# Flow control of the record scatters on the GPSIMD queue: lane numbering, landing waits and the release of record spans

A Trainium2 kernel in raw Bass, reviewed for correctness before it was run.

## The reference

~~~python
import numpy as np
import jax
import jax.numpy as jnp
def _softmax(x, axis=-1):
    return jax.nn.softmax(x, axis=axis)
def _gelu(x):
    return jax.nn.gelu(x, approximate=True)
def _silu(x):
    return jax.nn.silu(x)
def _sigmoid(x):
    return jax.nn.sigmoid(x)
def _layernorm(x, axis=-1, eps=1e-05):
    m = jnp.mean(x, axis=axis, keepdims=True)
    v = jnp.var(x, axis=axis, keepdims=True)
    return (x - m) / jnp.sqrt(v + eps)
def _scatter_add(tgt, idx, src, axis=0):
    return tgt.at[idx].add(src)
def _segment_sum(src, seg, n):
    return jax.ops.segment_sum(src, seg, n)
kernel_name = 'mk_gnn_resnorm_d4_gnn_r8_49c298'
def setup_inputs(seed: int=0):
    np.random.seed(seed)
    _w = jnp.asarray
    def _rec_inputs():
        import jax
        import jax.numpy as jnp
        _gk = jax.random.key(seed)
        x = -0.0005121 + 1.001 * jax.random.normal(jax.random.fold_in(_gk, 1), (12500, 32), jnp.float32)
        _s = jax.random.randint(jax.random.fold_in(_gk, 2), (200000,), 0, 12500, jnp.int32)
        _d = jax.random.randint(jax.random.fold_in(_gk, 3), (200000,), 0, 12500, jnp.int32)
        _loop = jnp.arange(12500, dtype=jnp.int32)
        src = jnp.concatenate([_s, _d, _loop])
        dst = jnp.concatenate([_d, _s, _loop])
        _o = jnp.argsort(dst, stable=True)
        src = src[_o]
        dst = dst[_o]
        edge_attr_32 = -8.16379e-05 + 0.999858 * jax.random.normal(jax.random.fold_in(_gk, 12), (412500, 32), jnp.float32)
        edge_weight = jax.random.uniform(jax.random.fold_in(_gk, 14), (412500,), jnp.float32, 0.0, 1)
        return (x, src, dst, edge_attr_32, edge_weight)
    x, src, dst, edge_attr_32, edge_weight = _rec_inputs()
    def _L0_gnn_setup():
        import jax, jax.numpy as jnp
        import numpy as np
        N_NODES = 12500
        N_EDGES = 200000
        D_FEAT = 32
        key = jax.random.key(seed)
        k1, k2, k3 = jax.random.split(key, 3)
        features = jax.random.normal(k1, (N_NODES, D_FEAT), dtype=jnp.float32)
        src = jax.random.randint(k2, (N_EDGES,), 0, N_NODES, dtype=jnp.int64)
        dst = jax.random.randint(k3, (N_EDGES,), 0, N_NODES, dtype=jnp.int64)
        return {'features': features, 'src': src, 'dst': dst}
    _L0_gnn_all = _L0_gnn_setup()
    _L0_gnn_in = {k: v for k, v in _L0_gnn_all.items() if k in ()}
    del _L0_gnn_all
    def _L1_gnn_setup():
        import jax, jax.numpy as jnp
        import numpy as np
        N_NODES = 12500
        N_EDGES = 400000
        D = 32
        N_LAYERS = 5
        def _gine_layer(x, edge_attr, src, dst, eps_l, W1_l, b1_l, W2_l, b2_l, n_nodes):
            msg = jax.nn.relu(x[src] + edge_attr)
            agg = jax.ops.segment_sum(msg, dst, num_segments=n_nodes)
            h = (1.0 + eps_l) * x + agg
            h = jax.nn.relu(h @ W1_l.T + b1_l)
            return h @ W2_l.T + b2_l
        key = jax.random.key(seed)
        ks = jax.random.split(key, 8)
        x = jax.random.normal(ks[0], (N_NODES, D), dtype=jnp.float32)
        edge_attr = jax.random.normal(ks[1], (N_EDGES, D), dtype=jnp.float32)
        edge_index = jax.random.randint(ks[2], (2, N_EDGES), 0, N_NODES, dtype=jnp.int64)
        eps = jnp.zeros((N_LAYERS,), dtype=jnp.float32)
        scale = 1.0 / np.sqrt(D)
        W1 = jax.random.normal(ks[3], (N_LAYERS, D, D), dtype=jnp.float32) * scale
        b1 = jax.random.normal(ks[4], (N_LAYERS, D), dtype=jnp.float32) * scale
        W2 = jax.random.normal(ks[5], (N_LAYERS, D, D), dtype=jnp.float32) * scale
        b2 = jax.random.normal(ks[6], (N_LAYERS, D), dtype=jnp.float32) * scale
        return {'x': x, 'edge_attr': edge_attr, 'eps': eps, 'W1': W1, 'b1': b1, 'W2': W2, 'b2': b2, 'edge_index': edge_index}
    _L1_gnn_all = _L1_gnn_setup()
    _L1_gnn_in = {k: v for k, v in _L1_gnn_all.items() if k in ('eps', 'W1', 'b1', 'W2', 'b2')}
    del _L1_gnn_all
    def _L2_gnn_setup():
        import jax, jax.numpy as jnp
        import numpy as np
        N_NODES = 12500
        N_EDGES = 200000
        F_IN = 32
        F_OUT = 32
        key = jax.random.key(seed)
        kx, kr, kc, kv, kw = jax.random.split(key, 5)
        x = jax.random.normal(kx, (N_NODES, F_IN), dtype=jnp.float32)
        rows = jnp.sort(jax.random.randint(kr, (N_EDGES,), 0, N_NODES, dtype=jnp.int64))
        cols = jax.random.randint(kc, (N_EDGES,), 0, N_NODES, dtype=jnp.int64)
        vals = jax.random.uniform(kv, (N_EDGES,), dtype=jnp.float32)
        weight = jax.random.normal(kw, (F_IN, F_OUT), dtype=jnp.float32) / np.sqrt(F_IN)
        return {'x': x, 'rows': rows, 'cols': cols, 'vals': vals, 'weight': weight}
    _L2_gnn_all = _L2_gnn_setup()
    _L2_gnn_in = {k: v for k, v in _L2_gnn_all.items() if k in ('weight',)}
    del _L2_gnn_all
    def _L3_gnn_setup():
        import jax, jax.numpy as jnp
        import numpy as np
        N_NODES = 12500
        N_EDGES = 250000
        C = 32
        key = jax.random.key(seed)
        k1, k2, k3, k4 = jax.random.split(key, 4)
        x = jax.random.normal(k1, (N_NODES, C), dtype=jnp.float32)
        edge_index = jax.random.randint(k2, (2, N_EDGES), 0, N_NODES, dtype=jnp.int64)
        initrange = 0.1
        w_src = jax.random.uniform(k3, (C,), dtype=jnp.float32, minval=-initrange, maxval=initrange)
        w_tgt = jax.random.uniform(k4, (C,), dtype=jnp.float32, minval=-initrange, maxval=initrange)
        gate_bias = jnp.zeros((1,), dtype=jnp.float32)
        return {'x': x, 'edge_index': edge_index, 'w_src': w_src, 'w_tgt': w_tgt, 'gate_bias': gate_bias}
    _L3_gnn_all = _L3_gnn_setup()
    _L3_gnn_in = {k: v for k, v in _L3_gnn_all.items() if k in ('w_src', 'w_tgt', 'gate_bias')}
    del _L3_gnn_all
    return {'x': x, 'src': src, 'dst': dst, 'edge_attr_32': edge_attr_32, 'edge_weight': edge_weight, 'L1_gnn_eps': _L1_gnn_in['eps'], 'L1_gnn_W1': _L1_gnn_in['W1'], 'L1_gnn_b1': _L1_gnn_in['b1'], 'L1_gnn_W2': _L1_gnn_in['W2'], 'L1_gnn_b2': _L1_gnn_in['b2'], 'L2_gnn_weight': _L2_gnn_in['weight'], 'L3_gnn_w_src': _L3_gnn_in['w_src'], 'L3_gnn_w_tgt': _L3_gnn_in['w_tgt'], 'L3_gnn_gate_bias': _L3_gnn_in['gate_bias']}
def reference(x, src, dst, edge_attr_32, edge_weight, L1_gnn_eps, L1_gnn_W1, L1_gnn_b1, L1_gnn_W2, L1_gnn_b2, L2_gnn_weight, L3_gnn_w_src, L3_gnn_w_tgt, L3_gnn_gate_bias):
    import jax
    import jax.numpy as jnp
    def _L0_gnn_ref(features, src, dst):
        import jax, jax.numpy as jnp
        import numpy as np
        N_NODES = 12500
        N_EDGES = 200000
        D_FEAT = 32
        messages = features[src]
        h = jax.ops.segment_sum(messages, dst, num_segments=N_NODES)
        return h
    def _L1_gnn_ref(x, edge_attr, eps, W1, b1, W2, b2, edge_index):
        import jax, jax.numpy as jnp
        import numpy as np
        N_NODES = 12500
        N_EDGES = 400000
        D = 32
        N_LAYERS = 5
        def _gine_layer(x, edge_attr, src, dst, eps_l, W1_l, b1_l, W2_l, b2_l, n_nodes):
            msg = jax.nn.relu(x[src] + edge_attr)
            agg = jax.ops.segment_sum(msg, dst, num_segments=n_nodes)
            h = (1.0 + eps_l) * x + agg
            h = jax.nn.relu(h @ W1_l.T + b1_l)
            return h @ W2_l.T + b2_l
        src = edge_index[0]
        dst = edge_index[1]
        n_nodes = x.shape[0]
        out = x
        for l in range(N_LAYERS):
            out = jax.nn.relu(_gine_layer(x, edge_attr, src, dst, eps[l], W1[l], b1[l], W2[l], b2[l], n_nodes))
        return out
    def _L2_gnn_ref(x, rows, cols, vals, weight):
        import jax, jax.numpy as jnp
        import numpy as np
        N_NODES = 12500
        N_EDGES = 200000
        F_IN = 32
        F_OUT = 32
        gathered = x[cols] * vals[:, None]
        z = jax.ops.segment_sum(gathered, rows, num_segments=x.shape[0])
        return z @ weight
    def _L3_gnn_ref(x, edge_index, w_src, w_tgt, gate_bias):
        import jax, jax.numpy as jnp
        import numpy as np
        N_NODES = 12500
        N_EDGES = 250000
        C = 32
        N = x.shape[0]
        src = edge_index[0]
        dst = edge_index[1]
        ones = jnp.ones(src.shape[0], dtype=x.dtype)
        deg = jax.ops.segment_sum(ones, src, num_segments=N)
        deg_inv_sqrt = jnp.where(deg > 0, deg ** (-0.5), 0.0)
        norm = deg_inv_sqrt[src] * deg_inv_sqrt[dst]
        x_j = x[src]
        x_i = x[dst]
        gate = jax.nn.sigmoid(x_j @ w_src + x_i @ w_tgt + gate_bias[0])
        msg = (norm * gate)[:, None] * x_j
        out = jax.ops.segment_sum(msg, dst, num_segments=N)
        return out
    edge_index = jnp.stack([src, dst])
    x = _layernorm(x + _L0_gnn_ref(x, src, dst), axis=-1)
    x = _layernorm(x + _L1_gnn_ref(x, edge_attr_32, L1_gnn_eps, L1_gnn_W1, L1_gnn_b1, L1_gnn_W2, L1_gnn_b2, edge_index), axis=-1)
    x = _layernorm(x + _L2_gnn_ref(x, src, dst, edge_weight, L2_gnn_weight), axis=-1)
    x = _layernorm(x + _L3_gnn_ref(x, edge_index, L3_gnn_w_src, L3_gnn_w_tgt, L3_gnn_gate_bias), axis=-1)
    return x
_drawn_inputs = setup_inputs
def setup_inputs(seed=0):
    import zlib
    import numpy as np
    out = dict(_drawn_inputs(seed))
    spreads = {'L1_gnn_eps': (0.0, 0.8)}
    factors = {'L1_gnn_b1': 8.0, 'L1_gnn_b2': 2.786, 'L3_gnn_w_src': 8.0, 'L3_gnn_w_tgt': 8.0}
    for name, (base, spread) in spreads.items():
        noise = np.random.default_rng([zlib.crc32(name.encode()), seed]).standard_normal(out[name].shape)
        drawn = base * np.exp(spread * noise) if base else spread * noise
        out[name] = jnp.asarray(drawn.astype(out[name].dtype))
    for name, factor in factors.items():
        out[name] = (out[name] * factor).astype(out[name].dtype)
    return out
~~~

## The kernel before

This version passed the check below.

Parts that the change does not touch are left out, as marked.

~~~python
from contextlib import ExitStack
import concourse.bass as bass
from concourse import mybir
F32 = mybir.dt.float32
BF16 = mybir.dt.bfloat16
F8 = mybir.dt.float8e4
I32 = mybir.dt.int32
I16 = mybir.dt.int16
ALU = mybir.AluOpType
ACT = mybir.ActivationFunctionType
X = mybir.AxisListType.X
P = 128
D = 32
G = 62
EC = P * G
HB = 98
NP = HB * P
BG = 14
BPC = HB // BG
SBG = 10
SBPC = -(-HB // SBG)
ROWS = P * HB
WIDE = 3 * 32 + 1
REC = D + 1
WIN = 256
YA = D + 1
BANK = 512
EPS = 1e-5
TILE = 125
QUAD = 4
FILLS = 16
LANES = 8
SPANS = ((0, 16), (16, 32), (32, 48), (48, 62))
BATCH = 8
WHOLE = (P - 1) // 16 * 16
RING = 4
FOUND = 5
HALF = SBG // 2
LEAD = 3
class Chunk:
    def __init__(self, turn, slot):
        self.turn, self.slot = turn, slot
        self.number = 2 * turn + slot
class Block:
    layout = (BPC, BG)
    def __init__(self, turn, place):
        self.turn, self.place = turn, place
        self.per_chunk, self.n = self.layout
        self.per_turn = 2 * self.per_chunk
        self.number = self.per_turn * turn + place
        self.chunk = 2 * turn + place // self.per_chunk
        self.par = place // self.per_chunk
        self.b = place % self.per_chunk
        self.slot = place % 2
        self.third = self.number % 3
        self.fourth = place % RING
        self.h0 = self.n * self.b
        self.n = min(self.n, HB - self.h0)
        self.hs = slice(self.h0, self.h0 + self.n)
        self.across = slice(self.h0 * P, (self.h0 + self.n) * P)
    def ahead(self, k):
        past, place = divmod(self.place + k, self.per_turn)
        return type(self)(self.turn + past, place)
class PassBlock(Block):
    def __init__(self, b, chunk, count):
        self.b, self.chunk, self.count = b, chunk, count
        self.number = count * b + chunk
        self.h0 = BG * b
class SourceBlock(Block):
    layout = (SBPC, SBG)
def build_program(nc, x, src, dst, edge_attr, edge_weight, eps, w1, b1, w2, b2, w_lin, w_src, w_tgt,
                  gate_bias, out):
    N = x.shape[0]
    E = src.shape[0]
    L = eps.shape[0]
    NCH = -(-E // EC)
    TURNS = NCH // 2
    BLOCKS = NCH * BPC
    SBLOCKS = NCH * SBPC
    FULL = (NCH - 1) * EC
    LAST_P = (E - FULL) // G
    LAST_G = (E - FULL) % G
    NT = NP + 2 * P
    QUADS = E // (QUAD * TILE)
    TILES = QUAD * QUADS
    REST = N - (P - 1) * HB
    assert NCH % 2 == 0 and x.shape[1] == D and 0 < REST <= HB
    assert 96 <= LAST_P < P - 1 and LAST_G > 0 and E % (QUAD * TILE) == 0
    slot_dram = [nc.dram_tensor(f"slot_table{c}", (ROWS + EC, REC), F32, kind="Internal").ap() for c in range(NCH)]
    row_dram = nc.dram_tensor("row_table", (NCH, 2, HB, P), BF16, kind="Internal").ap()
    near_dram = nc.dram_tensor("source_marks", (NCH, P, HB * P // 2), BF16, kind="Internal").ap()
    far_dram = nc.dram_tensor("target_marks", (NCH, BPC, P, BG * P), BF16, kind="Internal").ap()
    w_dram = nc.dram_tensor("slot_weight", (NCH, P, HB), F32, kind="Internal").ap()
    x2p_dram = nc.dram_tensor("x2_parts", (NT, 3 * D), BF16, kind="Internal").ap()
    bp_dram = nc.dram_tensor("target_parts", (NT, 4), BF16, kind="Internal").ap()
    t_dram = nc.dram_tensor("node_table", (NT, D), F32, kind="Internal").ap()
    y_dram = nc.dram_tensor("gated_table", (NT, D + 2), F32, kind="Internal").ap()
    z_dram = nc.dram_tensor("sum_table", (NT, REC), F32, kind="Internal").ap()
    with ExitStack() as ctx:
        def sb(name, shape, dt=F32, scope=ctx):
            return scope.enter_context(nc.sbuf_tensor(name, shape, dt))
        def sem(name):
            return ctx.enter_context(nc.semaphore(name))
        banks = ctx.enter_context(nc.psum_tensor("banks", [P, 8, BANK], F32))
# ... lines 105 to 121 left out
        idx_now = sb("idx_now", [P, 2, G], I32, early)
        recs = sb("recs", [P, 2, G, REC], F32, early)
        w_now = sb("w_now", [P, 2, G], F32, early)
        sort = ExitStack()
# ... lines 126 to 241 left out
        class GeneralRoom:
            def __init__(self, words):
                at = [0]
                def take(n, dt=F32):
                    at[0] += n
                    piece = words[0:TILE, at[0] - n:at[0]]
                    return piece if dt is F32 else piece.bitcast(dt)
                self.ends = take(2 * QUAD, I32).rearrange("p (a j) -> p a j", a=2)
                self.attr = take(QUAD * D).rearrange("p (j f) -> p j f", f=D)
# ... lines 251 to 265 left out
        def far(bank, first, n):
            return banks[:, bank, first:first + n].bitcast(BF16).rearrange("p (h t) -> p h t", t=2)
        words_of = lambda tile: tile[:, :, :].rearrange("p h t -> p (h t)").bitcast(F32)
        far_d = far(5, 0, WIN)
# ... lines 270 to 284 left out
        slots_zeroed = [sem(f"slots_zeroed{s}") for s in (0, 1)]
        scattered = [sem(f"scattered{k}") for k in range(LANES)]
        staged, spent = sem("staged"), sem("spent")
        worst_made, worst_summed, flagged = sem("worst_made"), sem("worst_summed"), sem("flagged")
        hot_t_made = [sem(f"hot_t_made{q}") for q in range(4)]
        hot_d_made = [sem(f"hot_d_made{q}") for q in range(4)]
        gathered = [sem(f"gathered{q}") for q in range(4)]
        taken = [sem(f"taken{q}") for q in range(4)]
        first_made = sem("first_made")
        rest_made = {q: sem(f"rest_made{q}") for q in (1, 2, 3)}
        msg_made = {q: sem(f"msg_made{q}") for q in (1, 2, 3)}
        summed = [sem(f"summed{q}") for q in range(4)]
        added = {q: sem(f"added{q}") for q in (0, 1, 3)}
        near_kept, near_out = sem("near_kept"), [sem(f"near_out{s}") for s in (0, 1)]
        far_kept, far_out = sem("far_kept"), [sem(f"far_out{s}") for s in (0, 1)]
        lo_in = [sem(f"lo_in{r}") for r in range(SBPC)]
        rec_back = [sem(f"rec_back{r}") for r in range(BPC)]
        dl_in = [sem(f"dl_in{r}") for r in range(BPC)]
        w_copied, w_out = sem("w_copied"), [sem(f"w_out{s}") for s in (0, 1)]
        chunk_in = [[sem(f"chunk_in{q}_{s}") for s in (0, 1)] for q in range(2)]
        logits_made, gated = sem("logits_made"), sem("gated")
        nodes_zeroed, sums_cleared = sem("nodes_zeroed"), sem("sums_cleared")
        win_in = chunk_in[0] + [sem(f"win_in{r}") for r in range(2, RING)]
        weights_in, pass_kept = sem("weights_in"), hot_t_made[3]
        turned = {q: sem(f"turned{q}") for q in (0, 1, 3)}
        params_cleared = {q: sem(f"params_cleared{q}") for q in (1, 2)}
        params_in = {q: sem(f"params_in{q}") for q in (1, 2)}
        tabled = sem("tabled")
        inner_made = {q: sem(f"inner_made{q}") for q in (1, 2)}
        inner_turned = {q: sem(f"inner_turned{q}") for q in (1, 2)}
        inner_copied = {q: sem(f"inner_copied{q}") for q in (1, 2)}
        hidden, rectified = sem("hidden"), sem("rectified")
        projected = {q: sem(f"projected{q}") for q in (1, 2)}
        evacuated = {q: sem(f"evacuated{q}") for q in (1, 2)}
        centred = [sem(f"centred{q}") for q in range(4)]
        rooted = [sem(f"rooted{q}") for q in range(4)]
        ready = [sem(f"ready{q}") for q in range(4)]
        stored = [sem(f"stored{q}") for q in range(4)]
        deg_made, deg_rooted = sem("deg_made"), sem("deg_rooted")
        ends_in, extra_in = lo_in[0:4], lo_in[4]
        rows_got = [[hot_t_made[j] for j in range(QUAD)], [hot_d_made[j] for j in range(QUAD)]]
        ends_got = rec_back[0:QUAD]
        tile_out = [dl_in[0:QUAD], [taken[j] for j in range(QUAD)]]
        keys_made, keys_turned = lo_in[5:7]
        same_made, tile_sum, totals_made = rec_back[4:7]
        tiles_done, z_zeroed, z_back = dl_in[4:7]
        gate_in, gate_out = chunk_in[0]
        quads_done = chunk_in[1][0]
        gen_ready = w_copied
        before_used, parts_made, passed = sem("before_used"), sem("parts_made"), sem("passed")
        def tables_zeroed(j):
            return 16 + 16 * min(BATCH * (j + 1), NCH - 2)
        def landed(k, chunks, more=0):
            return 16 * (chunks * len(range(k, G, LANES)) + more)
        def wait_scattered(eng, chunks):
            for k in range(LANES):
                eng.wait_ge(scattered[k], landed(k, chunks))
        def wait_alone(eng, semaphore, value):
            eng.wait_ge(semaphore, value)
            eng.sem_inc(passed, 1)
        def chunks(eng, first=0):
            with eng.Fori(first, TURNS - 1) as i:
                for slot in (0, 1):
                    yield Chunk(i, slot), False
            for slot in (0, 1):
                yield Chunk(TURNS - 1, slot), slot == 1
        def sweep(eng):
            with eng.Fori(0, TURNS - 1) as i:
                for place in range(14):
                    yield Block(i, place), 14
            for place in range(14):
                yield Block(TURNS - 1, place), 13 - place
        def source_sweep(eng):
            with eng.Fori(0, TURNS - 1) as i:
                for place in range(2 * SBPC):
                    yield SourceBlock(i, place), 2 * SBPC
            for place in range(2 * SBPC):
                yield SourceBlock(TURNS - 1, place), 2 * SBPC - 1 - place
        def straight():
            for n in range(BLOCKS):
                yield Block(n // 14, n % 14), BLOCKS - 1 - n
        def by_pass():
            for n in range(BLOCKS):
                yield nth(n), BLOCKS - 1 - n
        def nth(n):
            return PassBlock(n // NCH, n % NCH, NCH)
        def window_base(eng, entry):
            reg = eng.alloc_register(nc.get_next_instruction_name() + "_base")
            eng.load([reg], windows[0:1, bass.ds(entry, 1)])
            return eng.snap(reg, donate=True, min_val=0, max_val=NP)
        def fast_or_general(eng, fast, general):
            eng.wait_ge(flagged, 1)
            irregular = eng.value_load(flag[0:1, 0:1], min_val=0, max_val=1)
            with eng.If(irregular < 1):
                fast()
            with eng.Else():
                general()
        def node_view(table, cols):
            return table[0:NP, cols].rearrange("(l h) f -> l h f", h=HB)
        row = lambda v: v.rearrange("(a n) -> a n", a=1)
        last_layer = L - 1
        general_tables = (x, t_dram[0:N, :], t_dram[0:N, :], y_dram[0:N, :])
        block = ctx.enter_context(nc.Block())
        @block.sync
        def _(sp):
# ... lines 390 to 405 left out
            def load_recs(c):
                for k, (first, end) in enumerate(SPANS):
                    if c.turn and end < G:
                        sp.wait_ge(spent, (len(SPANS) - 1) * (c.number - 2) + k + 1)
                    elif c.turn:
                        wait_scattered(sp, c.number - 1)
                    sp.dma_start(recs[:, c.slot, first:end, 0:D],
                                 edge_attr[bass.ds(c.number * EC, EC), :].rearrange(
                                     "(p g) f -> p g f", g=G)[:, first:end, :]).then_inc(recs_in[c.slot], 16)
                sp.dma_start(w_now[:, c.slot, :],
                             edge_weight[bass.ds(c.number * EC, EC)].rearrange("(p g) -> p g", g=G)
                             ).then_inc(recs_in[c.slot], 16)
            def load_last_recs(c):
                mid_row = FULL + LAST_P * G
                sp.dma_start(recs[0:LAST_P, c.slot, :, 0:D],
                             edge_attr[FULL:mid_row, :].rearrange("(p g) f -> p g f", g=G)
                             ).then_inc(recs_in[c.slot], 16)
                sp.dma_start(recs[LAST_P:LAST_P + 1, c.slot, 0:LAST_G, 0:D],
                             edge_attr[mid_row:E, :].rearrange("(p g) f -> p g f", p=1)
                             ).then_inc(recs_in[c.slot], 16)
# ... lines 426 to 477 left out
            def store_out():
                sp.wait_ge(ready[3], 1)
                for first, end in ((0, WHOLE), (WHOLE, P - 1)):
                    sp.dma_start(out[first * HB:end * HB, :].rearrange("(l h) f -> l h f", h=HB), xs[first:end, :, :]
                                 ).then_inc(stored[3], 16)
                sp.dma_start(out[(P - 1) * HB:N, :].rearrange("(l h) f -> l h f", h=REST), xs[P - 1:P, 0:REST, :]
# ... lines 484 to 512 left out
            def fast():
# ... lines 514 to 546 left out
                for blk, more in sweep(sp):
                    if blk.b == 1 and more >= BPC - 1:
                        sp.wait_ge(taken[3], blk.number)
                        load_chunk(blk.chunk + 1, 1 - blk.par)
# ... lines 551 to 555 left out
            def load_tiles(layer):
                if layer == 0:
                    sp.sem_inc(quads_done, 1)
                with sp.Fori(0, QUADS) as t:
                    sp.wait_ge(quads_done, t + (QUADS * layer + 1))
# ... lines 561 to 570 left out
                    sp.dma_start(z_dram.rearrange("(p a) q -> p a q", p=P),
                                 zeros[:, 0:REC].unsqueeze(1).to_broadcast([P, NT // P, REC])).then_inc(z_zeroed, 16)
                    load_tiles(layer)
                    sp.wait_ge(tiles_done, layer + 1)
                    sp.dma_start(rooms[layer].hs, node_view(z_dram, slice(0, D))).then_inc(z_back, 16)
                    if layer == 2:
                        with nc.allow_non_contiguous_dma(reason="one word per node"):
                            sp.dma_start(deg[:, :].unsqueeze(2), node_view(z_dram, slice(D, D + 1))
                                         ).then_inc(z_back, 16)
                    load_params(layer)
                    if layer < 3:
                        sp.wait_ge(ready[layer], 1)
                    if layer < 2:
                        sp.dma_start(node_view(t_dram, slice(0, D)), xs[:, :, :]).then_inc(stored[layer], 16)
                        sp.wait_ge(stored[layer], 16)
                    if layer == 2:
                        sp.dma_start(node_view(y_dram, slice(0, D)), room23.hs).then_inc(stored[2], 16)
                        with nc.allow_non_contiguous_dma(reason="one word per node"):
                            sp.dma_start(node_view(y_dram, slice(D, D + 1)), room23.a.unsqueeze(2)
                                         ).then_inc(stored[2], 16)
                            sp.dma_start(node_view(y_dram, slice(D + 1, D + 2)), room23.b.unsqueeze(2)
                                         ).then_inc(stored[2], 16)
                        sp.wait_ge(stored[2], 48)
                store_out()
            fast_or_general(sp, fast, general)
        @block.gpsimd
        def _(pool):
            pool.memset(ident[:, :], 0.0).then_inc(made, 1)
            pool.memset(ones[:, :], 1.0).then_inc(made, 1)
            pool.memset(below[:, :], 1.0).then_inc(made, 1)
            pool.wait_ge(made, 3)
            pool.affine_select(out=ident[:, :], in_=ident[:, :], compare_op=ALU.not_equal, fill=1.0,
                               base=0, pattern=[[-1, P]], channel_multiplier=1).then_inc(numbered, 1)
            pool.affine_select(out=below[:, :], in_=below[:, :], compare_op=ALU.is_gt, fill=0.0,
                               base=0, pattern=[[1, P]], channel_multiplier=-1).then_inc(numbered, 1)
            for tile, pattern, base, mult in (
                    (part_col[:, 0:1], [[0, 1]], 0, 1), (part_col[:, 1:2], [[0, 1]], 1, 1),
                    (part_col[:, 2:3], [[0, 1]], 1 + P, 1), (iota_h[:, :, :], [[1, HB], [0, 2]], 0, 0),
                    (iota_r[:, :, :], [[1, P], [0, 2]], 0, 0), (iota_d[:, :, :], [[1, WIN], [0, 2]], 1, 0), (edge_no[:, :], [[1, G]], 0, G)):
                pool.iota(tile, pattern=pattern, base=base, channel_multiplier=mult,
                          allow_small_or_imprecise_dtypes=True).then_inc(numbered, 1)
            pool.memset(earlier[:, :, :], 1.0).then_inc(made, 1)
            pool.wait_ge(made, 4)
            pool.affine_select(out=earlier[:, :, :], in_=earlier[:, :, :], compare_op=ALU.is_gt, fill=0.0,
                               base=0, pattern=[[1, G], [0, P]], channel_multiplier=-1).then_inc(numbered, 1)
            def wait_run(c, g):
                for lane in range(LANES):
                    pool.wait_ge(scattered[lane], landed(lane, c.number, len(range(lane, g, LANES))))
            def scatter_chunk(c, loads):
                pool.wait_ge(ranked, c.number + 1)
                pool.wait_ge(recs_in[c.slot], 16 * (len(SPANS) + 1) * c.turn + 16 * loads)
                if c.turn == 0:
                    pool.wait_ge(slots_zeroed[c.slot], 16)
                else:
                    pool.wait_ge(slots_zeroed[0], tables_zeroed((c.number - 2) // BATCH))
                pool.tensor_copy(idx_now[:, c.slot, :], idx[:, c.number, :]).then_inc(staged, 1)
                pool.tensor_copy(recs[:, c.slot, :, D], w_now[:, c.slot, :]).then_inc(staged, 1)
                pool.wait_ge(staged, 2 * c.number + 2)
                for g in range(G):
                    lane = g % LANES
                    if g and lane == 0:
                        wait_run(c, g)
                    if g in (16, 32, 48):
                        pool.sem_inc(spent, 1)
                    pool.indirect_dma_start(
                        out=slot_dram[c.number], out_offset=bass.IndirectOffsetOnAxis(ap=idx_now[:, c.slot, g:g + 1], axis=0),
                        in_=recs[:, c.slot, g, :], in_offset=None).then_inc(scattered[lane], 16)
                wait_run(c, G)
            for number in range(NCH):
                scatter_chunk(Chunk(number // 2, number % 2), 4 if number == NCH - 1 else len(SPANS) + 1)
            wait_scattered(pool, NCH)
            def make_last(q, at, ring):
                for n in range(BLOCKS):
                    pool.wait_ge(rest_made[q], n + 1)
                    pool.tensor_tensor(msg3[:, n % ring, :, at + D:at + 2 * D], msg3[:, n % ring, :, at:at + D],
                                       top3[:, n % ring, :, at:at + D], ALU.subtract).then_inc(msg_made[q], 1)
            def fast():
                make_last(2, D + 1, RING)
                for slot in (0, 1):
                    pool.wait_ge(far_out[slot], 16 + 16 * (BLOCKS // 2))
                pool.wait_ge(deg_made, 1)
                pool.memset(agg3[:, :], 0.0).then_inc(sums_cleared, 1)
                make_last(3, D, 3)
            def general():
                pool.affine_select(out=gen.lower, in_=ones[0:TILE, 0:TILE], compare_op=ALU.is_gt, fill=0.0,
                                   base=0, pattern=[[-1, TILE]], channel_multiplier=1).then_inc(gen_ready, 1)
                pool.iota(gen.dump, pattern=[[0, 1]], base=NP, channel_multiplier=1,
                          allow_small_or_imprecise_dtypes=True).then_inc(gen_ready, 1)
                for layer in range(4):
                    table = general_tables[layer]
                    cols = table.shape[1]
                    half, past = layer // 2, 16 * QUADS * (layer % 2)
                    if layer:
                        pool.wait_ge(stored[layer - 1], 48 if layer == 3 else 16)
                    pool.wait_ge(z_zeroed, 16 * (layer + 1))
                    with pool.Fori(0, QUADS) as t:
                        wait_alone(pool, ends_in[layer], 32 * t + 32)
                        for j in range(QUAD):
                            near = 1 if layer == 2 else 0
                            pool.indirect_dma_start(
                                out=gen.got[:, 0:cols], out_offset=None, in_=table,
                                in_offset=bass.IndirectOffsetOnAxis(ap=gen.ends[:, near, j:j + 1], axis=0)
                            ).then_inc(rows_got[half][j], 16)
                            if layer == 3:
                                pool.indirect_dma_start(
                                    out=gen.got2[:, 0:cols], out_offset=None, in_=table,
                                    in_offset=bass.IndirectOffsetOnAxis(ap=gen.ends[:, 1, j:j + 1], axis=0)
                                ).then_inc(ends_got[j], 16)
                            wait_alone(pool, totals_made, QUAD * t + (TILES * layer + j + 1))
                            pool.indirect_dma_start(
                                out=z_dram, out_offset=bass.IndirectOffsetOnAxis(ap=gen.target, axis=0),
                                in_=gen.totals, in_offset=None, compute_op=ALU.add).then_inc(tile_out[half][j], 16)
                            wait_alone(pool, tile_out[half][j], 16 * t + (past + 16))
                        pool.sem_inc(quads_done, 1)
                    pool.sem_inc(tiles_done, 1)
            fast_or_general(pool, fast, general)
        across = lambda v: v.unsqueeze(2).to_broadcast([P, HB, D])
        along = lambda v: v.unsqueeze(1).to_broadcast([P, HB, D])
        @block.vector
        def _(dve):
# ... lines 691 to 711 left out
            dve.drain()
            v.tensor_scalar(under[:, :, :], rest[:, :, :], 0.0, None, ALU.is_lt)
            dve.wait_ge(lows_turned, 1)
            v.tensor_reduce(base_col[:, 0:1], banks[0:NCH, 6, 0:P], X, ALU.min)
            v.tensor_reduce(base_col[:, 1:2], banks[0:NCH, 6, P:2 * P], X, ALU.max)
            dve.drain()
            v.scalar_tensor_tensor(out=hi[:, :, :], in0=under[:, :, :], scalar=float(HB), in1=rest[:, :, :],
                                   op0=ALU.mult, op1=ALU.add)
            v.tensor_scalar(base_wide[:, :], ones[0:NCH, :], base_col[:, 0:1], None, ALU.mult)
            v.tensor_tensor(spread[:, :], base_col[:, 1:2], base_col[:, 0:1], ALU.subtract)
            dve.wait_ge(numbered, 9)
            v.tensor_copy(banks[:, 7, 0:HB], words_of(iota_h))
            v.tensor_copy(banks[:, 7, HB:HB + P], words_of(iota_r))
            dve.drain().then_inc(base_made, 1)
            dve.sem_inc(before_used, 2)
            pairs = lambda tile, c: tile[:, bass.ds(c.number, 1), :].rearrange("p c (a t) -> p (c a) t", t=2)
            by_h = lambda t: t.unsqueeze(2).to_broadcast([P, 31, HB, 2])
# ... lines 729 to 736 left out
            v.tensor_tensor(stack[:, :], ident[:, 0:D], ident[:, D:2 * D], ALU.add)
            v.tensor_scalar(spread[:, :], spread[:, :], WIN - 0.5, None, ALU.is_ge)
            dve.drain()
            v.tensor_tensor(stack[:, :], stack[:, :], ident[:, 2 * D:3 * D], ALU.add)
# ... lines 741 to 749 left out
            def rank_chunk(c):
# ... lines 751 to 753 left out
                v.tensor_copy(far_words(1), pairs(dl, c).rearrange("p a t -> p (a t)").bitcast(F32))
                for first, end in ((0, 10), (10, 20), (20, 31)):
                    v.tensor_tensor(mine[:, first:end], mine[:, first:end], hot_h[:, c.slot, first:end], ALU.mult)
                    dve.drain()
                dve.wait_ge(moved_done, c.number + 1)
# ... lines 759 to 782 left out
                dve.drain().then_inc(moved_made, 1)
            for c, last in chunks(dve):
                if not last:
                    make_hot_h(Chunk(c.turn + c.slot, 1 - c.slot))
                rank_chunk(c)
            v.tensor_reduce(worst[:, 0:1], most[:, :], X, ALU.max)
            dve.drain()
            v.tensor_scalar(worst[:, 0:1], worst[:, 0:1], P - 0.5, None, ALU.is_ge)
            dve.drain().then_inc(worst_made, 1)
            dve.wait_ge(worst_summed, 1)
            v.tensor_scalar(flag[:, 0:1], banks[0:1, 7, BANK - 1:BANK], 1.0, None, ALU.min)
            dve.drain().then_inc(flagged, 1)
            def split(parts_of, rest):
# ... lines 796 to 801 left out
            def nodes(layer, sums, fast):
                room = rooms[layer]
                if layer == 1:
# ... lines 805 to 807 left out
                    v.tensor_copy(room.wt.rearrange("f a g -> f (a g)"), banks[:, 7, 0:2 * P]).then_inc(tabled, 1)
                    v.tensor_scalar(room.scale, room.scale, 1.0, None, ALU.add)
                    if fast:
                        dve.wait_ge(turned[1], 1)
# ... lines 812 to 815 left out
                    for g, blocks in enumerate(groups):
                        dve.wait_ge(projected[1], g + 1)
                        n = len(blocks)
                        v.tensor_tensor(room.hs[:, blocks[0]:blocks[0] + n, :],
                                        room.b2_all.unsqueeze(1).to_broadcast([P, n, D]),
# ... lines 821 to 825 left out
                if layer == 2:
                    v.memset(room.wt, 0.0).then_inc(params_cleared[2], 1)
                    v.tensor_scalar(stat[:, :], deg[:, :], 1.0, None, ALU.min)
                    v.tensor_scalar(dis[:, :], deg[:, :], 1.0, None, ALU.max)
                    dve.drain().then_inc(deg_made, 1)
                    dve.sem_inc(inner_made[2], 1)
                    dve.wait_ge(deg_rooted, 1)
                    v.reciprocal(dis[:, :], dis[:, :])
                    dve.drain()
                    v.tensor_tensor(dis[:, :], dis[:, :], stat[:, :], ALU.mult)
                    for g, blocks in enumerate(groups):
                        dve.wait_ge(projected[2], g + 1)
                        rows = xs[:, blocks[0]:blocks[-1] + 1, :]
                        v.tensor_tensor(rows, rows, banks[:, 4 + g % 4, 0:len(blocks) * D].rearrange(
                            "p (b f) -> p b f", f=D), ALU.add).then_inc(evacuated[2], 1)
                if layer == 3:
# ... lines 842 to 852 left out
                dve.drain()
                v.tensor_scalar(stat[:, :], stat[:, :], 1.0 / D, None, ALU.mult)
                dve.drain()
                v.tensor_tensor(xs[:, :, :], xs[:, :, :], across(stat[:, :]), ALU.subtract)
# ... lines 857 to 864 left out
                dve.drain()
                if layer < 2 and fast:
                    v.tensor_copy(room.hs, xs[:, :, :])
                    if layer == 0:
# ... lines 869 to 871 left out
                if layer == 2:
# ... lines 873 to 881 left out
                    dve.drain()
                    v.tensor_scalar(room.b, room.b, room.bias, None, ALU.add)
                    dve.drain()
                    if fast:
# ... lines 886 to 909 left out
            def make_hot_td(blk):
# ... lines 911 to 914 left out
                for k in (0, 1):
                    v.tensor_scalar(hot_td[:, blk.number % RING, k, :], dl_bc[:, room_of(blk)], part_col[:, 1 + k:2 + k],
                                    None, ALU.is_equal).then_inc(hot_t_made[2], 1)
            def add_sums(q, table, before_chunk, par, seen):
                dve.wait_ge(summed[q], seen)
# ... lines 920 to 923 left out
            def start_sweep(q):
                if q != 2:
                    dve.sem_inc(added[q], 1)
            def sum_sources():
                start_sweep(0)
# ... lines 929 to 977 left out
            def sum_targets():
                v.memset(msg3[:, :, :, D], 1.0)
                dve.sem_inc(taken[2], RING - 1)
                dve.wait_ge(weights_in, 16)
                def take(blk):
# ... lines 983 to 1019 left out
                for blk, more in by_pass():
# ... lines 1021 to 1026 left out
                    make_hot_s(blk)
                    if blk.b and blk.chunk == 3:
                        keep_pass(blk.b - 1)
                keep_pass(BPC - 1)
# ... lines 1031 to 1034 left out
            def sum_gated():
                start_sweep(3)
                dve.wait_ge(sums_cleared, 1)
                def found(blk):
                    return banks[:, blk.third, 0:BG * 36].rearrange("p (g f) -> p g f", f=36)
                def make_logits(blk):
                    dve.wait_ge(gathered[3], blk.number + 3)
# ... lines 1042 to 1089 left out
            def general():
# ... lines 1091 to 1097 left out
                for layer in range(4):
                    half, past = layer // 2, 16 * QUADS * (layer % 2)
                    key = 0 if layer == 2 else 1
                    with dve.Fori(0, QUADS) as t:
                        for j in range(QUAD):
# ... lines 1103 to 1108 left out
                            dve.drain()
                            v.tensor_scalar(gen.wide, ones[0:TILE, 0:TILE], gen.key, None, ALU.mult)
                            dve.drain().then_inc(keys_made, 1)
                            dve.wait_ge(keys_turned, number + 1)
                            v.tensor_scalar(gen.same, banks[0:TILE, 0, 0:TILE], gen.key, None, ALU.is_equal)
                            dve.drain()
                            v.tensor_tensor(gen.wide, gen.same, gen.lower, ALU.mult)
# ... lines 1116 to 1125 left out
                            if layer == 1:
                                v.tensor_tensor(gen.got[:, 0:D], gen.got[:, 0:D], gen.attr[:, j, :], ALU.add)
                                dve.drain()
                                v.tensor_scalar(gen.msg[:, 0:D], gen.got[:, 0:D], 0.0, None, ALU.max)
                            if layer == 2:
                                v.tensor_scalar(gen.msg[:, 0:D], gen.got[:, 0:D], gen.weight[:, j:j + 1], None,
                                                ALU.mult)
                            if layer == 3:
# ... lines 1134 to 1136 left out
                                dve.wait_ge(gate_out, QUAD * t + (j + 1))
                                v.tensor_scalar(gen.msg[:, 0:D], gen.got[:, 0:D], gen.logit, None, ALU.mult)
                            dve.drain().then_inc(same_made, 1)
                            dve.wait_ge(tile_sum, number + 1)
# ... lines 1141 to 1147 left out
        def _(act):
# ... lines 1149 to 1156 left out
            for p in range(LAST_P + 1, P):
                act.dma_start(dst_n[p:p + 1, NCH - 1, :], row(dst[E - G:E])).then_inc(dst_in, 16)
            act.sem_inc(rows_copied, 1)
            act.sem_inc(prefix_copied, 4)
            for slot in (0, 1):
                act.sem_inc(rows_out[slot], 16)
                act.sem_inc(w_out[slot], 16)
                act.sem_inc(far_out[slot], 16)
                act.sem_inc(near_out[slot], 16)
            act.sem_inc(near_kept, RING)
            act.sem_inc(taken[0], 1)
            act.sem_inc(far_kept, 4)
            def copy_prefixes(c):
                act.wait_ge(grouped, c.number + 1)
# ... lines 1171 to 1189 left out
            copy_prefixes(Chunk(0, 0))
            for c, last in chunks(act):
                if not last:
                    copy_prefixes(Chunk(c.turn + c.slot, 1 - c.slot))
# ... lines 1194 to 1200 left out
            def nodes(layer):
                room = rooms[layer]
                def copy_rows(g):
                    act.wait_ge(inner_turned[layer], g + 1)
                    if layer == 2 and g >= 2:
                        act.wait_ge(projected[2], g - 1)
                    m = len(groups[g]) * D
                    s.copy(room.inner[0:m, g % 2, :], banks[0:m, g % 2, 0:P]).then_inc(inner_copied[layer], 1)
                if layer == 2:
                    act.wait_ge(deg_made, 1)
                    s.activation(dis[:, :], dis[:, :], ACT.Sqrt).then_inc(deg_rooted, 1)
                    for g in range(len(groups)):
                        copy_rows(g)
                if layer == 1:
                    copy_rows(0)
                    for g in range(len(groups)):
                        if g + 1 < len(groups):
                            copy_rows(g + 1)
                        act.wait_ge(hidden, g + 1)
                        if g >= 2:
                            act.wait_ge(projected[1], g - 1)
                        m = len(groups[g]) * D
                        s.activation(room.inner2[0:m, g % 2, :], banks[0:m, 2 + g % 2, 0:P], ACT.Relu,
                                     bias=room.b1_col[0:m, :]).then_inc(rectified, 1)
# ... lines 1225 to 1329 left out
        def _(pe):
# ... lines 1331 to 1482 left out
            def sum_targets():
                def gather(n, turn, r):
# ... lines 1485 to 1492 left out
                    mm.then_inc(gathered[2], 1)
                def scatter(n, r, bank):
                    pe.wait_ge(hot_d_made[2], n + 1)
                    pe.wait_ge(msg_made[2], n + 1)
# ... lines 1497 to 1580 left out
_INS = ["x", "src", "dst", "edge_attr_32", "edge_weight", "L1_gnn_eps", "L1_gnn_W1", "L1_gnn_b1",
        "L1_gnn_W2", "L1_gnn_b2", "L2_gnn_weight", "L3_gnn_w_src", "L3_gnn_w_tgt", "L3_gnn_gate_bias"]
def kernel(**inputs):
# ... lines 1584 to 1588 left out
    for name in _INS:
        a = np.ascontiguousarray(inputs[name])
        arrays[name] = a
        args.append(nc.dram_tensor(name, a.shape, mybir.dt.from_np(a.dtype), kind="ExternalInput").ap())
    n, d = inputs["x"].shape
    args.append(nc.dram_tensor("out", (n, d), F32, kind="ExternalOutput").ap())
# ... lines 1595 to 1598 left out
~~~

## The change

The scatters of edge records into the slot tables were issued in runs of eight, and the queue drained completely after each run and at the end of each chunk. The new version numbers scatters across all chunks, takes the lane semaphore from that global number, and every `RUN` scatters waits for all but the newest `FLYING`. One scatter therefore stays in flight over each wait, and the drain at the chunk boundary goes away. Span releases to the loader (`spent`) now come from a list of thresholds, each posted once the landed count has passed it.

~~~diff
--- before.py
+++ after.py
@@ -29,8 +29,10 @@
 TILE = 125
 QUAD = 4
 FILLS = 16
 LANES = 8
+RUN = 4
+FLYING = 1
 SPANS = ((0, 16), (16, 32), (32, 48), (48, 62))
 BATCH = 8
 WHOLE = (P - 1) // 16 * 16
 RING = 4
@@ -333,13 +335,14 @@
         gen_ready = w_copied
         before_used, parts_made, passed = sem("before_used"), sem("parts_made"), sem("passed")
         def tables_zeroed(j):
             return 16 + 16 * min(BATCH * (j + 1), NCH - 2)
-        def landed(k, chunks, more=0):
-            return 16 * (chunks * len(range(k, G, LANES)) + more)
+        def wait_landed(eng, scatters):
+            for lane in range(LANES):
+                if scatters > lane:
+                    eng.wait_ge(scattered[lane], 16 * len(range(lane, scatters, LANES)))
         def wait_scattered(eng, chunks):
-            for k in range(LANES):
-                eng.wait_ge(scattered[k], landed(k, chunks))
+            wait_landed(eng, G * chunks)
         def wait_alone(eng, semaphore, value):
             eng.wait_ge(semaphore, value)
             eng.sem_inc(passed, 1)
         def chunks(eng, first=0):
@@ -612,11 +615,14 @@
             pool.memset(earlier[:, :, :], 1.0).then_inc(made, 1)
             pool.wait_ge(made, 4)
             pool.affine_select(out=earlier[:, :, :], in_=earlier[:, :, :], compare_op=ALU.is_gt, fill=0.0,
                                base=0, pattern=[[1, G], [0, P]], channel_multiplier=-1).then_inc(numbered, 1)
-            def wait_run(c, g):
-                for lane in range(LANES):
-                    pool.wait_ge(scattered[lane], landed(lane, c.number, len(range(lane, g, LANES))))
+            room = [G * c + end for c in range(NCH) for _, end in SPANS[:-1]]
+            def wait_run(scatter):
+                wait_landed(pool, scatter - FLYING)
+                while room and room[0] <= scatter - FLYING:
+                    room.pop(0)
+                    pool.sem_inc(spent, 1)
             def scatter_chunk(c, loads):
                 pool.wait_ge(ranked, c.number + 1)
                 pool.wait_ge(recs_in[c.slot], 16 * (len(SPANS) + 1) * c.turn + 16 * loads)
                 if c.turn == 0:
@@ -626,17 +632,14 @@
                 pool.tensor_copy(idx_now[:, c.slot, :], idx[:, c.number, :]).then_inc(staged, 1)
                 pool.tensor_copy(recs[:, c.slot, :, D], w_now[:, c.slot, :]).then_inc(staged, 1)
                 pool.wait_ge(staged, 2 * c.number + 2)
                 for g in range(G):
-                    lane = g % LANES
-                    if g and lane == 0:
-                        wait_run(c, g)
-                    if g in (16, 32, 48):
-                        pool.sem_inc(spent, 1)
+                    scatter = G * c.number + g
+                    if scatter and scatter % RUN == 0:
+                        wait_run(scatter)
                     pool.indirect_dma_start(
                         out=slot_dram[c.number], out_offset=bass.IndirectOffsetOnAxis(ap=idx_now[:, c.slot, g:g + 1], axis=0),
-                        in_=recs[:, c.slot, g, :], in_offset=None).then_inc(scattered[lane], 16)
-                wait_run(c, G)
+                        in_=recs[:, c.slot, g, :], in_offset=None).then_inc(scattered[scatter % LANES], 16)
             for number in range(NCH):
                 scatter_chunk(Chunk(number // 2, number % 2), 4 if number == NCH - 1 else len(SPANS) + 1)
             wait_scattered(pool, NCH)
             def make_last(q, at, ring):
~~~

## The check

The check is the build for the chip, then a run in the instruction-level simulator with its race detector on. The run must end, and the outputs must be finite and agree with the reference within bounds. The ways it can end:

A. it passes
B. a data race: two accesses to the same memory (SBUF, PSUM or DRAM) that nothing orders, a PSUM bank conflict among them
C. a semaphore race: a wait that different increments can meet, or an increment or clear that is not ordered with a wait and can change what the wait sees
D. deadlock or hang: instructions wait on each other for ever, whether the build finds the cycle, the simulator stops, or the run times out
E. NaN or inf turns up in an output or on the way
F. wrong values: finite, but they differ from the reference by more than the check allows
G. a read of memory that was never written or still holds another tile's data, or an access out of bounds
H. the build refuses the kernel: no space, an operand or instruction that the hardware rules do not allow, or a check of the builder such as low-precision accumulation
I. the chip stops the program with an error

## The review, before the run

**Lane semaphores.** The Trainium skill's DMA page warns that two DMAs in flight on one semaphore can satisfy a wait early. At scatter s, a multiple of 4, `wait_landed(pool, scatter - FLYING)` covers every index below s-1. Only s-1 can still be flying, and s to s+3 join it, so at most five consecutive scatters are in flight on eight lanes. The previous user of the lane of s+r is s+r-8, at most s-5, which is already awaited. Each lane therefore has one DMA in flight. The wait on the lane of s-1 asks only for s-9 and earlier, which the wait at s-4 already covered. Safe.

**Counts.** `len(range(lane, scatters, LANES))` counts the lane's scatters below the bound, and the guard `scatters > lane` skips empty lanes. NCH is 52, so there are 52·62 = 3224 scatters, which is 403 per lane. The final `wait_scattered(pool, NCH)` asks each lane for 6448, which is exactly what it receives. Safe.

**`spent`.** The loader waits for `(len(SPANS) - 1) * (c.number - 2) + k + 1`, three releases per chunk. `room` holds 62c+16, 62c+32 and 62c+48 in order. Each is popped only after `wait_landed` has covered that threshold.
- For even c the third pops at 62c+52, and for odd c at 62c+50, both inside the chunk.
- The last threshold is 62·51+48 = 3210, and the wait at 3212 covers 3211.
- No release is lost or early, and none waits on a later load, so there is no cycle with `recs_in`.

**Removed drain, `idx_now` and `recs`.** Chunk n overwrites `idx_now[:, c.slot, :]` and column D of `recs`, last read by chunk n-2. The waits during chunk n-1 cover all of chunk n-2 before the `tensor_copy`. Scatters still flying belong to chunk n-1 and read the other slot. `staged` still orders the copies before the scatters.

**Loader against scatters.** The first three spans wait on `spent`. The last span and `w_now` follow `wait_scattered(sp, c.number - 1)`, now all scatters below 62(n-1), which is all of chunk n-2. That also follows Pool's read of `w_now`, since the copy completes before those scatters are issued. Later lane increments come only after Pool has awaited the counted ones, so this wait has one meaning.

**DRAM.** Scatters in flight across a boundary go to different `slot_dram` tensors. The zeroing waits are unchanged. Inside a chunk fewer scatters overlap than before, five against eight.

**Numerics, shapes, space.** Nothing new is allocated, and indices, sources and destinations of the scatters are unchanged. Pool issues about 6,400 landing waits in place of about 3,300, which affects time only.

**Least trusted place.** `wait_landed` needs a Python integer, because it uses `range(lane, scatters, LANES)` and a Python `if`. The old `landed` was linear in `chunks` and would also accept a loop register. Pool's calls are integers, from `for number in range(NCH)`. The loader's call passes `c.number - 1`, and the loop that calls `load_recs` is not shown. `edge_attr[bass.ds(c.number * EC, EC), :]` and the `first` argument of `chunks` hint that this loop could be an `sp.Fori`. In that case the program would fail while being built.

Against that, the slot tables are a Python list, zeroed in batches indexed by chunk. `if c.turn` also reads naturally as a test of an integer. The removed name `landed` has no visible user left, though a use in hidden code would break the build as well. This suspicion is left open here. The run-time protocol itself holds at every step.

Chances: A 0.64, B 0.04, C 0.05, D 0.02, E 0.005, F 0.015, G 0.01, H 0.21, I 0.01.

Forecast: A.

## The result

The version passed the check. It also gave the right result on a Trainium2 chip.

## Why

**One scatter per lane.** The Trainium skill's DMA page says that two DMAs in flight on one semaphore can let a wait pass early. The version avoids this by arithmetic.
- `wait_landed(pool, scatter - FLYING)` at scatter s, a multiple of four, leaves only s-1 outstanding. Scatters s to s+3 then join it, so at most five consecutive scatters fly on eight lanes.
- The previous user of the lane of s+r is s+r-8, at the latest s-5, and that one has been awaited.
- The condition is `RUN + FLYING <= LANES`. With `RUN = 8` and `FLYING = 1`, scatters s-1 and s+7 would share a lane in flight, and engine completions of the second could fill the count awaited for the first (not run).

**Lane and count use the same number.** The increment goes to `scattered[scatter % LANES]`, and the wait counts `len(range(lane, scatters, LANES))`, both from the global index.
- There are 52 chunks of 62 scatters, so 3224 in all and 403 per lane. Each lane ends at 6448, which is what the final `wait_scattered(pool, NCH)` asks.
- 62 is not a multiple of 8. Had the lane stayed `g % LANES`, lanes 6 and 7 would receive only seven increments a chunk, 364 in all, or 5824. That falls short of the 6448 in the final wait, and Pool would stop long before it: the wait at scatter 64 would ask lane 6 for eight scatters when only seven had been issued on it (not run).

**Releases to the loader.** `room[0] <= scatter - FLYING` uses the same bound as the wait just before it.
- In an even chunk c the three releases come at 62c+20, 62c+36 and 62c+52. In an odd chunk they come at 62c+18, 62c+34 and 62c+50.
- Three releases per chunk match the loader's `(len(SPANS) - 1) * (c.number - 2) + k + 1`. All fall inside the chunk, so no release depends on a load that waits for it.
- Had the test been `room[0] <= scatter`, an even chunk would release span (0, 16) at 62c+16 while scatter 62c+15 could still be reading it. The loader could then overwrite a record in flight (not run).

**Chunk boundary without the drain.** Chunk n overwrites `idx_now[:, c.slot, :]` and column D of `recs`, last read by chunk n-2.
- If chunk n-1 is even, its last wait is at g = 60 and leaves g = 59 to 61 flying. If it is odd, the last wait is at g = 58 and leaves g = 57 to 61 flying.
- Either way chunk n-2 is wholly landed, and the scatters still flying read the other slot. With one slot instead of two, those scatters would still be reading what chunk n overwrites, and some wait for them, here or through the loader, would have to come before the copies (not run).

**Last span and `w_now`.** The loader waits on `wait_scattered(sp, c.number - 1)`, now all scatters below 62(n-1), which includes all of chunk n-2. The `w_now` load follows in program order. Pool's copy out of `w_now` finished before those scatters were issued, by `pool.wait_ge(staged, 2 * c.number + 2)`.

**What is not settled.** `wait_landed` needs a Python integer. Pool's callers supply one. The loop that calls `load_recs` is left out, but the finished build shows that its argument was acceptable. No run varied `RUN` or `FLYING`, and no timing is shown, so whether the new schedule is faster is unknown.

## On a chip

This version also gave the right result on a Trainium2 chip, so nothing is open on the values of that run. A simulator pass alone may leave open the order in which the DMA engines finish their shares of a scatter; the Trainium skill's DMA page describes such early counts on trn2, and the code guards against them by keeping one scatter per lane.

## The review in hindsight

The forecast was right. The deciding step was the lane argument: "at most five consecutive scatters are in flight on eight lanes", followed by naming the previous user of each lane and the wait that covers it. That closed both the semaphore race and the early count.

The release arithmetic was also worked for even and odd chunks separately. This matters because 62 is not a multiple of four, so the wait points shift by two from chunk to chunk.

The 0.21 on H rested mainly on whether `c.number - 1` in `load_recs` is a Python integer. The calling loop is left out. The two clues the review weighed, the Python list of slot tables and `if c.turn`, pointed the right way, and the build confirmed them. There is no real flaw in the review.

## What to carry to other kernels

When a full drain is replaced by a wait for all but the newest few, add the scatters issued between waits to those left flying, and check that the sum does not exceed the number of semaphores in rotation. Check that the increment and the wait number the transfers in the same way, above all when the chunk length is not a multiple of the rotation. Check that buffer releases use the landed count, not the issued count, and that the buffer slots cover what still flies over the boundary.
